# A change to a kernel

A Trainium2 kernel in raw Bass. Each change is traced through the code before it is run; then its result is given, and at the end why.

## The inputs

From the reference program:

~~~python
kernel_name = 'mk_perceiver_d4_seqx_r8_e424c1'
~~~

The reference program's inputs, by name, type and shape:

~~~text
x: float32 [2, 128, 256]
ctx_2048: float32 [2, 2048, 256]
mask_BxS2_ik0: int32 [2, 2048]
mask_Bx1xSxS_fk0: float32 [2, 1, 128, 128]
mask_BxS2_ff1: float32 [2, 2048]
L0_xattn_Wq: float32 [256, 256]
L0_xattn_Wg: float32 [256, 256]
L0_xattn_bg: float32 [256]
L0_xattn_Wkv: float32 [512, 256]
L0_xattn_Wo: float32 [256, 256]
L0_attn_Wq: float32 [256, 256]
L0_attn_bq: float32 [256]
L0_attn_Wk: float32 [256, 256]
L0_attn_bk: float32 [256]
L0_attn_Wv: float32 [256, 256]
L0_attn_bv: float32 [256]
L0_attn_Wo: float32 [256, 256]
L0_attn_bo: float32 [256]
L0_ffn_W1: float32 [1024, 256]
L0_ffn_W2: float32 [256, 1024]
L0_ffn_W3: float32 [1024, 256]
L1_xattn_Wq: float32 [256, 256]
L1_xattn_bq: float32 [256]
L1_xattn_Wk: float32 [256, 256]
L1_xattn_bk: float32 [256]
L1_xattn_Wv: float32 [256, 256]
L1_xattn_bv: float32 [256]
L1_xattn_Wo: float32 [256, 256]
L1_xattn_bo: float32 [256]
L1_xattn_ln_gamma: float32 [256]
L1_xattn_ln_beta: float32 [256]
L1_xattn_residual_scale: float32 []
L1_attn_w_qkv: float32 [256, 6144]
L1_attn_w_o: float32 [2048, 256]
L1_ffn_weight: float32 [256, 256]
L1_ffn_norm_weight: float32 [256]
L2_xattn_Wq: float32 [256, 256]
L2_xattn_Wk: float32 [256, 256]
L2_xattn_Wv: float32 [256, 256]
L2_xattn_Wo: float32 [256, 256]
L2_xattn_gate: float32 [1, 32, 1, 1]
L2_attn_wq_a: float32 [256, 64]
L2_attn_q_a_norm_w: float32 [64]
L2_attn_wq_b: float32 [64, 2048]
L2_attn_wkv_a: float32 [256, 128]
L2_attn_kv_a_norm_w: float32 [64]
L2_attn_wkv_b: float32 [64, 2048]
L2_attn_wo: float32 [1024, 256]
L2_ffn_W_up: float32 [1024, 256]
L2_ffn_b_up: float32 [1024]
L2_ffn_W_down: float32 [128, 1024]
L2_ffn_b_down: float32 [128]
L2_ffn_W_q: float32 [1024, 128]
L2_ffn_keys: float32 [8, 45, 2, 64]
L2_ffn_down_embed: float32 [2048, 128]
L2_ffn_up_embed: float32 [2048, 256]
L3_xattn_Wq: float32 [256, 256]
L3_xattn_bq: float32 [256]
L3_xattn_Wk: float32 [256, 256]
L3_xattn_bk: float32 [256]
L3_xattn_Wv: float32 [256, 256]
L3_xattn_bv: float32 [256]
L3_xattn_Wqf: float32 [64, 16]
L3_xattn_Wkf: float32 [64, 16]
L3_xattn_Wo: float32 [256, 256]
L3_xattn_bo: float32 [256]
L3_attn_Wq: float32 [256, 256]
L3_attn_Wk: float32 [256, 256]
L3_attn_Wv: float32 [256, 256]
L3_attn_Wo: float32 [256, 256]
L3_ffn_gate_w: float32 [256, 64]
L3_ffn_bias: float32 [64]
L3_ffn_w_gate: float32 [64, 256, 96]
L3_ffn_w_up: float32 [64, 256, 96]
L3_ffn_w_down: float32 [64, 96, 256]
L3_ffn_ws_gate: float32 [256, 96]
L3_ffn_ws_up: float32 [256, 96]
L3_ffn_ws_down: float32 [96, 256]
~~~

## The kernel

This version passes the check below. Parts that the changes do not touch are left out, as marked.

~~~python
from contextlib import ExitStack
import numpy as np
import concourse.bass as bass
from concourse import mybir
ALU = mybir.AluOpType
ACT = mybir.ActivationFunctionType
AX = mybir.AxisListType.X
F32 = mybir.dt.float32
BF16 = mybir.dt.bfloat16
I32 = mybir.dt.int32
U32 = mybir.dt.uint32
P = 128
B = 2
D = 256
KC = D // P
T = B * P
S2 = 2048
NT = S2 // P
# ... lines 19 to 44 left out
    keep = 1.0 - ramp
# ... lines 46 to 97 left out
        self.at, n = {}, 0
# ... lines 99 to 107 left out
        self.env, self.nc, self.name = env, env.nc, name
        self.stack, self.sems = ExitStack(), []
    def sb(self, name, shape, dt=F32):
        return self.stack.enter_context(self.nc.sbuf_tensor(f"{self.name}_{name}", shape, dt))
    def bank(self, name):
        return self.stack.enter_context(self.nc.psum_tensor(f"{self.name}_bank_{name}", [P, 512], F32))
    def banks(self, name, n):
        return self.stack.enter_context(self.nc.psum_tensor(f"{self.name}_banks_{name}", [P, n * 512], F32))
    def sem(self, name):
        s = self.nc.alloc_semaphore(f"{self.name}_{name}")
        self.sems.append(s)
        return s
# ... lines 120 to 127 left out
        self.eng, self.sem, self.n = eng, sem, 0
# ... lines 129 to 134 left out
        self.L = L
        self.sum, self.out = L.sb(f"{name}_plus_eps", [P, B]), L.sb(f"{name}_inv_sqrt", [P, B])
        self.s_sum, self.s_out = L.sem(f"{name}_plus_eps_ready"), L.sem(f"{name}_inv_sqrt_ready")
    def vector(self, dve, value, eps):
        self.L.nc.vector.tensor_scalar(self.sum[:, :], value, eps, None, ALU.add).then_inc(self.s_sum, 1)
        dve.wait_ge(self.s_out, 1)
# ... lines 141 to 146 left out
        self.L, self.bank = L, bank
        self.xn = L.sb("xn", [P, B, D])
        self.xT = L.sb("xT", [P, KC, T])
# ... lines 150 to 155 left out
    def vector(self, dve, chain):
        nc, x = self.L.nc, self.L.env.x
        for b in range(B):
            i = nc.vector.bn_stats(self.stats[:, b, :], x[:, b, :])
        chain(i)
        for b in range(B):
            i = nc.vector.bn_aggr(self.mv[:, b, :], self.stats[:, b, :])
        chain(i)
        self.rstd.vector(dve, self.mv[:, :, 1], LN_EPS)
        for b in range(B):
            nc.vector.tensor_scalar(self.xn[:, b, :], x[:, b, :], self.mv[:, b, 0:1], self.rstd.out[:, b:b + 1],
                                    ALU.subtract, ALU.mult).then_inc(self.s_norm, 1)
# ... lines 168 to 176 left out
    nc, ident = L.nc, L.env.const("ident")
# ... lines 178 to 184 left out
    def __init__(self, L, y, bank_t, bank_o, wo, bias=None, ys=B):
        self.L, self.y, self.bank_t, self.bank_o, self.wo, self.bias, self.ys = L, y, bank_t, bank_o, wo, bias, ys
        self.yT = L.sb("yT", [P, KC, T])
        self.s_y = L.sem("y_ready")
# ... lines 189 to 204 left out
    def vector(self, dve, chain):
        nc, x = self.L.nc, self.L.env.x[:, :, :].rearrange("p b d -> p (b d)")
        dve.wait_ge(self.s_out, 1)
        if self.bias is not None:
            xb = self.L.env.x
            chain(nc.vector.tensor_tensor(xb[:, :, :], xb[:, :, :],
                                          self.bias.unsqueeze(1).to_broadcast([P, B, D]), ALU.add))
        chain(nc.vector.tensor_tensor(x, x, self.bank_o[:, :], ALU.add))
def project_T(L, bank, w, xT, n_out=KC, cols=T):
    for m in range(n_out):
        for k in range(KC):
            i = L.nc.tensor.matmul(bank[:, m * cols:(m + 1) * cols], w[:, k, m * P:(m + 1) * P], xT[:, k, :],
                                   start=(k == 0), stop=(k == KC - 1))
    return i
# ... lines 219 to 225 left out
class LinearRead:
    VW = P + 1
    def __init__(self, L, banks, qf, y, ys_scale=None):
        self.L, self.banks, self.qf, self.y = L, banks, qf, y
# ... lines 230 to 233 left out
    def blocks(self, dve, chain, b):
        nc, const = self.L.nc, self.L.env.const
        for c in range(KC):
            at = c * self.VW
# ... lines 238 to 250 left out
    def divide(self, dve, chain, b, eps):
        nc = self.L.nc
        dve.wait_ge(self.s_att, b + 1)
        o = self.banks[b][:, 0:KC * (P + 8)].rearrange("p (c n) -> p c n", c=KC)
        chain(nc.vector.tensor_scalar(self.z[:, b, :].rearrange("p (c h) -> p c h", c=KC), o[:, :, P:P + 8], eps, None, ALU.add))
        chain(nc.vector.reciprocal(self.z[:, b, :], self.z[:, b, :]))
        yb = self.y[:, b, :].rearrange("p (h e) -> p h e", e=16)
        for c in range(KC):
            i = nc.vector.tensor_tensor(yb[:, c * 8:(c + 1) * 8, :], o[:, c, 0:P].rearrange("p (h e) -> p h e", e=16),
                                        self.z[:, b, c * 8:(c + 1) * 8].unsqueeze(2).to_broadcast([P, 8, 16]), ALU.mult)
        return i
# ... lines 262 to 265 left out
def layer_L0X(env):
    L = Layer(env, "L0X")
    nc, w = env.nc, env.weights("L0X")
    wq = w("Wq").rearrange("p (k n) -> p k n", k=KC)
    wg = w("Wg").rearrange("p (k n) -> p k n", k=KC)
    wkv = w("Wkv").rearrange("p (k n) -> p k n", k=KC)
    VW = LinearRead.VW
    bank_x, bank_q, bank_g = L.bank("xT"), L.bank("q"), L.bank("g")
    bank_kv = [L.bank(f"kv{j}") for j in range(3)]
    bank_s = [L.bank(f"summary{b}") for b in range(B)]
    head = Head(L, bank_x)
    y = L.sb("y", [P, B, D])
    tail = Tail(L, y, bank_q, bank_g, w("Wo"))
    qmin, qexp, qf = L.sb("qmin", [P, KC * T]), L.sb("qexp", [P, KC * T]), L.sb("qf", [P, KC, T])
    gate, gexp = L.sb("gate", [P, B, D]), L.sb("gexp", [P, B, D])
    NB = 3
# ... lines 282 to 285 left out
    vo = L.sb("v_ones", [P, NB, KC, VW])
    read = LinearRead(L, bank_s, qf, y)
    s_chain = L.sem("dve_chain")
    s_q, s_g, s_qmin, s_qexp, s_gexp, s_gp = (L.sem(n) for n in
# ... lines 290 to 295 left out
    with L.block() as block:
# ... lines 297 to 300 left out
        def _(pe):
# ... lines 302 to 311 left out
            def summary(i):
                b, t = steps[i]
                pe.wait_ge(s_kf, i + 1)
                for c in range(KC):
                    m = nc.tensor.matmul(bank_s[b][:, c * VW:(c + 1) * VW], kf[:, i % NB, c * P:(c + 1) * P],
                                         vo[:, i % NB, c, :], start=(t == 0 and c == 0), stop=(t == NT - 1),
                                         skip_group_check=True)
# ... lines 319 to 323 left out
            project_T(L, bank_q, wq, head.xT).then_inc(s_q, 1)
            project(L, bank_g, wg, head.xT).then_inc(s_g, 1)
# ... lines 326 to 338 left out
        def _(act):
            def copy_kv(i):
# ... lines 341 to 344 left out
                nc.scalar.activation(vo[:, i % NB, :, 0:P],
                                     bank_kv[i % 3][:, D:2 * D].rearrange("p (c n) -> p c n", c=KC),
                                     ACT.Copy).then_inc(s_raw, 1)
            def exp_k(i):
                act.wait_ge(s_kmin, i + 1)
                nc.scalar.activation(kexp[:, i % NB, :], kmin[:, i % NB, :], ACT.Exp).then_inc(s_kexp, 1)
# ... lines 351 to 353 left out
            nc.scalar.activation(qexp[:, :], qmin[:, :], ACT.Exp).then_inc(s_qexp, 1)
            act.wait_ge(s_gp, 1)
            nc.scalar.activation(gexp[:, :, :], gate[:, :, :], ACT.Exp, scale=-1.0).then_inc(s_gexp, 1)
# ... lines 357 to 362 left out
        def _(dve):
            chain = Chain(dve, s_chain)
            nc.vector.memset(vo[:, :, :, P:VW], 1.0).then_inc(s_ones, 1)
            head.vector(dve, chain)
            dve.wait_ge(s_q, 1)
            nc.vector.tensor_scalar(qmin[:, :], bank_q[:, :], 0.0, None, ALU.min).then_inc(s_qmin, 1)
# ... lines 369 to 386 left out
            def blocks(b):
                dve.wait_ge(s_sum, NT * (b + 1))
# ... lines 389 to 397 left out
            for b in range(B):
                chain(read.divide(dve, chain, b, 1e-6))
                nc.vector.tensor_tensor(y[:, b, :], y[:, b, :], gate[:, b, :], ALU.mult).then_inc(tail.s_y, 1)
# ... lines 401 to 406 left out
def layer_L0A(env):
    L = Layer(env, "L0A")
    nc, w = env.nc, env.weights("L0A")
    wq, wk, wv = (w(n).rearrange("p (k n) -> p k n", k=KC) for n in ("Wq", "Wk", "Wv"))
    VW = LinearRead.VW
    bank_x, bank_q, bank_k, bank_v = L.bank("xT"), L.bank("q"), L.bank("k"), L.bank("v")
    bank_s = [L.bank(f"summary{b}") for b in range(B)]
    head = Head(L, bank_x)
    y = L.sb("y", [P, B, D])
    tail = Tail(L, y, bank_q, bank_k, w("Wo"), bias=w("bo"))
    qf, kf = L.sb("q_feature", [P, KC, T]), L.sb("k_feature", [P, B, D])
    vo = L.sb("v_ones", [P, B, KC, VW])
    read = LinearRead(L, bank_s, qf, y)
    s_chain, s_q, s_k, s_v, s_kv, s_sum = (L.sem(n) for n in
                                           ("dve_chain", "q_done", "k_done", "v_done", "k_and_v_ready", "summary_done"))
    env.prefetch(L, "L0F")
    with L.block() as block:
# ... lines 424 to 427 left out
        def _(pe):
# ... lines 429 to 431 left out
            project(L, bank_k, wk, head.xT).then_inc(s_k, 1)
            project(L, bank_v, wv, head.xT).then_inc(s_v, 1)
            project_T(L, bank_q, wq, head.xT).then_inc(s_q, 1)
# ... lines 435 to 450 left out
        def _(dve):
# ... lines 452 to 454 left out
            dve.wait_ge(s_k, 1)
# ... lines 456 to 459 left out
            dve.wait_ge(s_v, 1)
# ... lines 461 to 464 left out
            dve.wait_ge(s_q, 1)
            for c in range(KC):
                i = nc.vector.tensor_scalar(qf[:, c, :], bank_q[:, c * T:(c + 1) * T], w("bq")[:, c:c + 1], 0.0,
                                            ALU.add, ALU.max)
            chain(i)
            qd = qf[:, :, :].rearrange("p c (b t) -> p (c b) t", b=B)
# ... lines 471 to 474 left out
            for b in range(B):
                read.divide(dve, chain, b, 1e-6).then_inc(tail.s_y, 1)
            tail.vector(dve, chain)
    L.close()
HID = 1024
# ... lines 480 to 483 left out
def layer_L0F(env):
    L = Layer(env, "L0F")
    nc, w = env.nc, env.weights("L0F")
    w1, w3 = (w(n).rearrange("p (k n) -> p k n", k=KC) for n in ("W1", "W3"))
    bank_x, bank_o = L.bank("xT"), L.bank("out")
    bank_g, bank_u = ([L.bank(f"{n}{j}") for j in range(2)] for n in ("gate", "up"))
    bank_w = [L.bank(f"w2_{j}") for j in range(2)]
    head = Head(L, bank_x)
    e, r, h = L.sb("tanh", [P, 2, 512]), L.sb("sig", [P, 2, 512]), L.sb("hidden", [P, HC, T])
    wa, wb = L.sb("w2_a", [P, HC, D]), L.sb("w2_b", [P, HC, D])
    s_chain, s_w, s_wc, s_fly, s_g, s_u, s_e, s_h, s_o = (L.sem(n) for n in (
        "dve_chain", "w2_rows_done", "w2_copied", "butterfly_step", "gate_done", "up_done", "tanh_ready", "hidden_ready", "out_done"))
    JOBS = HC // 2
    env.prefetch(L, "L1X")
    with L.block() as block:
# ... lines 499 to 502 left out
        def _(pe):
            env.wait_weights(pe, "L0F")
            for j in range(JOBS):
                if j >= 2:
                    pe.wait_ge(s_wc, j - 1)
                nc.tensor.matmul(bank_w[j % 2][:, :], env.const("hadamard"), w("W2")[:, j * 512:(j + 1) * 512],
# ... lines 509 to 511 left out
            for j in range(JOBS):
                if j >= 2:
                    pe.wait_ge(s_h, j - 1)
                for wt, bank, s in ((w1, bank_g, s_g), (w3, bank_u, s_u)):
                    for m in range(2):
                        for k in range(KC):
                            at = (2 * j + m) * P
                            i = nc.tensor.matmul(bank[j % 2][:, m * T:(m + 1) * T], wt[:, k, at:at + P], head.xT[:, k, :],
# ... lines 520 to 523 left out
            for b in range(B):
                for m in range(HC):
                    i = nc.tensor.matmul(bank_o[:, b * D:(b + 1) * D], h[:, m, b * P:(b + 1) * P], wb[:, m, :],
                                         start=(m == 0), stop=(m == HC - 1))
            i.then_inc(s_o, 1)
# ... lines 529 to 544 left out
        def _(act):
            for j in range(JOBS):
                act.wait_ge(s_w, j + 1)
                nc.scalar.activation(wa[:, 2 * j:2 * j + 2, :].rearrange("p a d -> p (a d)"), bank_w[j % 2][:, :], ACT.Copy,
                                     scale=0.5 * HID ** -0.5).then_inc(s_wc, 1)
                if j == 1:
                    head.scalar(act)
            for j in range(JOBS):
# ... lines 553 to 555 left out
                nc.scalar.activation(e[:, j % 2, :], bank_g[j % 2][:, :], ACT.Tanh, scale=0.5).then_inc(s_e, 1)
        @block.vector
        def _(dve):
            chain = Chain(dve, s_chain)
# ... lines 560 to 565 left out
                nc.vector.tensor_tensor(h[:, 2 * j:2 * j + 2, :].rearrange("p a t -> p (a t)"), r[:, j % 2, :],
                                        bank_u[j % 2][:, :], ALU.mult).then_inc(s_h, 1)
            dve.wait_ge(s_o, 1)
            x = env.x[:, :, :].rearrange("p b d -> p (b d)")
            chain(nc.vector.tensor_tensor(x, x, bank_o[:, :], ALU.add))
    L.close()
L1X = Fields([("Wq", KC * D), ("Wk", KC * D), ("Wv", KC * D), ("Wo", KC * D), ("bq", KC), ("bk", KC), ("bv", D),
              ("bo", D), ("gamma", D), ("beta", D), ("rs", 1)])
def pack_L1X(i):
    p = "L1_xattn_"
    return [tiles(i[f"{p}W{n}"].T) for n in "qkvo"] + [per_channel(i[p + "bq"]), per_channel(i[p + "bk"])] + \
        [every_row(i[p + n]) for n in ("bv", "bo", "ln_gamma", "ln_beta", "residual_scale")]
EXTRA_L1X = {"L1X_mask": lambda i: i["mask_BxS2_ik0"].reshape(B * NT, P).T}
def layer_L1X(env):
    L = Layer(env, "L1X")
    nc, w = env.nc, env.weights("L1X")
# ... lines 582 to 597 stand in the diff
    NP = 3
    sc, pr = L.sb("clipped", [P, NP, 8 * P]), L.sb("probs", [P, NP, 8 * P])
    oT = L.sb("readT", [P, 4 * P])
    rden = L.sb("inv_den", [P, B, NH])
# ... lines 602 to 614 stand in the diff
        def _(sp):
            sp.dma_start(mask_i[:, :], env.dram["L1X_mask"]).then_inc(s_mask, 16)
# ... lines 617 to 689 stand in the diff
            head.gpsimd(pool)
# ... lines 691 to 762 stand in the diff
                                          w("bo").unsqueeze(1).to_broadcast([P, B, D]), ALU.add))
            chain(nc.vector.tensor_scalar(delta[:, :, :], delta[:, :, :], rs[:, 0:1], None, ALU.mult))
            for b in range(B):
                i = nc.vector.bn_stats(dsq[:, b, :], delta[:, b, :])
            chain(i)
            for b in range(B):
                i = nc.vector.bn_aggr(dmv[:, b, :], dsq[:, b, :])
            chain(i)
            dinv.vector(dve, dmv[:, :, 1], LN_EPS)
            for b in range(B):
                i = nc.vector.tensor_scalar(delta[:, b, :], delta[:, b, :], dmv[:, b, 0:1], dinv.out[:, b:b + 1],
                                            ALU.subtract, ALU.mult)
            chain(i)
            chain(nc.vector.tensor_tensor(delta[:, :, :], delta[:, :, :], w("gamma").unsqueeze(1).to_broadcast([P, B, D]), ALU.mult))
            chain(nc.vector.tensor_tensor(delta[:, :, :], delta[:, :, :], w("beta").unsqueeze(1).to_broadcast([P, B, D]), ALU.add))
            chain(nc.vector.tensor_tensor(env.x[:, :, :], env.x[:, :, :], delta[:, :, :], ALU.add))
    L.close()
HG = 4
NG = 16 // HG
# ... lines 782 to 788 left out
def layer_L1A(env):
    L = Layer(env, "L1A")
    nc, w = env.nc, env.weights("L1A")
    SCALE = P ** -0.5
    bank_x, bank_o = L.bank("xT"), L.bank("out")
    bank_qk = [L.bank(f"qk{j}") for j in range(2)]
    bank_v, bank_c = L.bank("v"), L.bank("colsum")
    bank_s = [L.bank(f"scores{j}") for j in range(2)]
    head = Head(L, bank_x)
# ... lines 798 to 803 left out
    s_load = [L.sem(f"group{g}_loaded") for g in range(1, NG)]
    s_chain, s_qk, s_qkc, s_v, s_vc, s_s, s_nm, s_e, s_pn, s_c, s_val, s_out = (L.sem(n) for n in (
        "dve_chain", "qk_done", "qk_copied", "v_done", "v_copied", "scores_done", "neg_max_ready", "exp_ready",
        "probs_ready", "colsum_done", "values_scaled", "out_done"))
    units = [(g, b) for g in range(NG) for b in range(B)]
    env.prefetch(L, "L1F")
    def wt(g, part, h, k):
        src = w("group0") if g == 0 else more[:, g - 1, :]
        at = ((part * HG + h) * KC + k) * P
        return src[:, at:at + P]
    with L.block() as block:
# ... lines 815 to 820 left out
        def _(pe):
            def project_group(g):
                if g:
                    pe.wait_ge(s_load[g - 1], 16)
                for h in range(HG):
# ... lines 826 to 828 left out
                    for part in range(2):
                        for k in range(KC):
                            i = nc.tensor.matmul(bank_qk[n % 2][:, part * T:(part + 1) * T], wt(g, part, h, k), head.xT[:, k, :],
                                                 start=(k == 0), stop=(k == KC - 1))
                    i.then_inc(s_qk, 1)
                for j in range(HG // 2):
                    n = g * (HG // 2) + j
                    if n >= 1:
                        pe.wait_ge(s_vc, n)
                    for h in range(2):
                        for k in range(KC):
                            i = nc.tensor.matmul(bank_v[:, h * T:(h + 1) * T], wt(g, 2, 2 * j + h, k), head.xT[:, k, :],
                                                 start=(k == 0), stop=(k == KC - 1))
                    i.then_inc(s_v, 1)
            def scores(u):
                g, b = units[u]
                pe.wait_ge(s_qkc, (g + 1) * HG)
                if u >= 2:
                    pe.wait_ge(s_e, u - 1)
                for h in range(HG):
                    i = nc.tensor.matmul(bank_s[u % 2][:, h * P:(h + 1) * P], qk[:, g % 2, h, b * P:(b + 1) * P],
                                         qk[:, g % 2, h, T + b * P:T + (b + 1) * P], start=True, stop=True)
                i.then_inc(s_s, 1)
            def column_sums(u):
# ... lines 853 to 855 left out
                nc.tensor.matmul(bank_c[:, :], env.const("ones"), pn[:, u % 2, :, :].rearrange("p h t -> p (h t)"),
# ... lines 857 to 861 left out
            for g in range(NG):
                for b in range(B):
                    scores(g * B + b)
# ... lines 865 to 878 left out
        def _(act):
            def copy_group(g):
                for h in range(HG):
                    n = g * HG + h
                    act.wait_ge(s_qk, n + 1)
                    if g >= 2 and h == 0:
                        act.wait_ge(s_s, (g - 1) * B)
                    nc.scalar.activation(qk[:, g % 2, h, :], bank_qk[n % 2][:, :], ACT.Copy).then_inc(s_qkc, 1)
            def exps(u):
# ... lines 888 to 890 left out
                for h in range(HG):
                    i = nc.scalar.activation(ex[:, u % 2, h, :], bank_s[u % 2][:, h * P:(h + 1) * P], ACT.Exp,
                                             bias=nmx[:, u % 2, h:h + 1], scale=SCALE, accum_out=rsum[:, u % 2, h:h + 1])
# ... lines 894 to 902 left out
        def _(dve):
            chain = Chain(dve, s_chain)
            head.vector(dve, chain)
            def copy_values(g):
                for j in range(HG // 2):
                    dve.wait_ge(s_v, g * (HG // 2) + j + 1)
                    nc.vector.tensor_copy(vT[:, g % 2, 2 * j:2 * j + 2, :].rearrange("p h t -> p (h t)"),
                                          bank_v[:, :]).then_inc(s_vc, 1)
            def maxima(u):
                dve.wait_ge(s_s, u + 1)
# ... lines 913 to 946 left out
def layer_L1F(env):
    L = Layer(env, "L1F")
    nc, w = env.nc, env.weights("L1F")
    QP, QN, EPS_SCALE = 127.0, -128.0, 1e-5
    bank_x, bank_m, bank_w, bank_o = L.bank("xT"), L.bank("max"), L.bank("wsum"), L.bank("out")
    head = Head(L, bank_x)
# ... lines 953 to 959 left out
    wt, wq = L.sb("w_scaled", [P, KC * D]), L.sb("w_ternary", [P, KC, D], BF16)
    xqT = L.sb("xqT", [P, KC, T], BF16)
    s_chain, s_wabs, s_wsum, s_ms, s_am, s_mT, s_row, s_top, s_xq, s_turn, s_xqT, s_wq, s_out = (L.sem(n) for n in (
# ... lines 963 to 965 left out
    with L.block() as block:
# ... lines 967 to 970 left out
        def _(pe):
            pe.wait_ge(s_wabs, 1)
            nc.tensor.matmul(bank_w[:, 0:1], env.const("ones"), wsum[:, :], start=True, stop=True).then_inc(s_wsum, 1)
            pe.wait_ge(s_am, 1)
            nc.tensor.transpose(bank_m[0:1, 0:P], amax[:, :], env.const("ident")).then_inc(s_mT, 1)
            pe.wait_ge(s_row, 1)
            nc.tensor.matmul(bank_m[:, 0:1], env.const("ones")[0:1, :], row[:, :], start=True, stop=True).then_inc(s_top, 1)
# ... lines 978 to 990 left out
        def _(act):
# ... lines 992 to 994 left out
            nc.scalar.activation(xqT[:, :, :].rearrange("p k t -> p (k t)"), bank_x[:, :], ACT.Copy).then_inc(s_xqT, 1)
# ... lines 996 to 1035 left out
class SmallAttention:
    G = 4
    LOWEST = float(np.finfo(np.float32).min)
    def __init__(self, L, width, bank_s, bank_t, bank_o, mask):
        self.L, self.w, self.HT, self.NH = L, width, P // width, D // width
        self.bank_s, self.bank_t, self.bank_o, self.mask = bank_s, bank_t, bank_o, mask
        self.per = self.NH // self.G
        self.qT, self.kT = L.sb("self_qT", [P, KC, T]), L.sb("self_kT", [P, KC, T])
        self.qd = L.sb("self_q_blocks", [P, KC, self.HT, P])
        self.vo = L.sb("self_v_ones", [P, B, self.NH, width + 1])
        self.e, self.pT = L.sb("self_exp", [P, 2, self.G, P]), L.sb("self_probsT", [P, 2, self.G * P])
        self.mx, self.inv = L.sb("self_max", [P, 2, self.G]), L.sb("self_inv_den", [P, self.NH])
        self.s_qd, self.s_s, self.s_free, self.s_d, self.s_e, self.s_t, self.s_pT, self.s_o, self.s_y = (L.sem(n) for n in (
# ... lines 1049 to 1057 left out
    def tensor(self, pe, b):
        nc, G = self.L.nc, self.G
        def scores(g):
            m = b * self.per + g
            if m >= 2:
                pe.wait_ge(self.s_free, m - 1)
            for h in range(G):
                c, j = divmod(g * G + h, self.HT)
                i = nc.tensor.matmul(self.bank_s[m % 2][:, h * P:(h + 1) * P], self.qd[:, c, j, :],
                                     self.kT[:, c, b * P:(b + 1) * P], start=True, stop=True)
            i.then_inc(self.s_s, 1)
# ... lines 1069 to 1074 left out
                i = nc.tensor.transpose(self.bank_t[m % 2][:, h * P:(h + 1) * P], self.e[:, m % 2, h, :], self.L.env.const("ident"))
            i.then_inc(self.s_t, 1)
        def read(g):
            m = b * self.per + g
            pe.wait_ge(self.s_pT, m + 1)
            for h in range(G):
                at = (g * G + h) * (self.w + 1)
                i = nc.tensor.matmul(self.bank_o[b][:, at:at + self.w + 1], self.pT[:, m % 2, h * P:(h + 1) * P],
                                     self.vo[:, b, g * G + h, :], start=True, stop=True)
            i.then_inc(self.s_o, 1)
# ... lines 1085 to 1107 left out
    def vector(self, dve, chain, b):
        nc, G = self.L.nc, self.G
        for g in range(self.per):
            m = b * self.per + g
            dve.wait_ge(self.s_s, m + 1)
            if m >= 2:
                dve.wait_ge(self.s_t, m - 1)
            s = self.e[:, m % 2, :, :]
            nc.vector.scalar_tensor_tensor(out=s, in0=self.bank_s[m % 2][:, :].rearrange("p (h k) -> p h k", h=G),
                                           scalar=self.w ** -0.5, in1=self.mask(b).unsqueeze(1).to_broadcast([P, G, P]),
                                           op0=ALU.mult, op1=ALU.add).then_inc(self.s_free, 1)
            dve.wait_ge(self.s_free, m + 1)
            chain(nc.vector.tensor_reduce(self.mx[:, m % 2, :], s, AX, ALU.max))
            chain(nc.vector.tensor_scalar(self.mx[:, m % 2, :], self.mx[:, m % 2, :], self.LOWEST, None, ALU.max))
            nc.vector.scalar_tensor_tensor(out=s, in0=s, scalar=self.LOWEST,
                                           in1=self.mx[:, m % 2, :].unsqueeze(2).to_broadcast([P, G, P]),
                                           op0=ALU.max, op1=ALU.subtract).then_inc(self.s_d, 1)
# ... lines 1125 to 1138 left out
def pack_L2X(i):
    wk = i["L2_xattn_Wk"]
# ... lines 1141 to 1143 left out
def layer_L2X(env):
    L = Layer(env, "L2X")
    nc, w = env.nc, env.weights("L2X")
    wq, wk, wkp, wv = (w(n).rearrange("p (k n) -> p k n", k=KC) for n in ("Wq", "Wk", "Wkp", "Wv"))
    NH, HD, NC, NG = 32, 8, 3, 4
    TRIO, HC3 = 3 * P, 12
    VW, SCALE = HD + 1, HD ** -0.5
# ... lines 1151 to 1153 left out
    bank_o = L.bank("read")
    head = Head(L, ring[4])
    y = L.sb("y", [P, B, NC * HC3 * HD])
    tail = Tail(L, y, ring[0], ring[1], w("Wo"))
# ... lines 1158 to 1160 left out
    kT = L.sb("self_kT", [P, NC, B, P])
# ... lines 1162 to 1175 left out
    oT = L.sb("readT", [P, TRIO])
# ... lines 1177 to 1185 left out
     s_sy, s_y) = (L.sem(n) for n in names)
# ... lines 1187 to 1196 left out
        return sum(groups(c) for _, c in stages[:s])
    def heads_read(s, g):
        return sum(width(c, h) for _, c in stages[:s] for h in range(groups(c))) + \
            sum(width(stages[s][1], h) for h in range(g + 1))
    first = [[(j, blk, g) for j in range(3) for blk in range(4) for g in range(groups(c)) if j < width(c, g)] for _, c in stages]
    before = [sum(len(f) for f in first[:s]) for s in range(NSTG + 1)]
# ... lines 1203 to 1207 left out
    at = {}
# ... lines 1209 to 1310 left out
            def read(s, t):
                b, c = stages[s]
                n = s * NT + t
                pe.wait_ge(s_e, done(n + 1))
                if t == 0 and s:
                    pe.wait_ge(s_oc, s)
                for j in range(3):
                    for g in range(groups(c)):
                        if j < width(c, g):
                            h = HC3 * c + 3 * g + j
                            i = nc.tensor.matmul(bank_o[32 * g:32 * g + 32, j * P:(j + 1) * P],
                                                 cvp[:, t, h * VW:h * VW + 32], ex[:, n % NE, g, j * P:(j + 1) * P],
                                                 start=(t == 0 and j == 0), stop=(t == NT - 1), skip_group_check=True)
                            if j == width(c, g) - 1:
                                i.then_inc(s_o, 1)
# ... lines 1326 to 1418 left out
            def copy_read(s):
                act.wait_ge(s_o, done((s + 1) * NT))
                if s:
                    act.wait_ge(s_ot, s)
                nc.scalar.activation(oT[:, :], bank_o[:, 0:TRIO], ACT.Copy).then_inc(s_oc, 1)
# ... lines 1424 to 1505 left out
            def divide(s):
                b, c = stages[s]
                iv = inv[:, :].rearrange("p (g j) -> p g j", g=NG)
                yc = y[:, b, HC3 * HD * c:HC3 * HD * (c + 1)]
                dve.wait_ge(s_sot, s + 1)
                o = bank_of(s_sy, s + 1)[:, :].rearrange("p (g j e) -> p g j e", g=NG, e=32)[:, :, 0:3, :]
                chain(nc.vector.reciprocal(iv, o[:, :, :, HD]))
                nc.vector.tensor_tensor(yc.rearrange("p (g j e) -> p g j e", g=NG, e=HD), o[:, :, :, 0:HD],
                                        iv.unsqueeze(3).to_broadcast([P, NG, 3, HD]), ALU.mult).then_inc(s_sy, 1)
                dve.wait_ge(s_sy, s + 1)
                dve.wait_ge(s_ot, s + 1)
                o = bank_of(s_y, s + 1)[:, 0:TRIO].rearrange("p (j g e) -> p g j e", g=NG, e=32)
                chain(nc.vector.reciprocal(iv, o[:, :, :, HD]))
                chain(nc.vector.tensor_tensor(inv[:, :], inv[:, :], tg[:, HC3 * c:HC3 * (c + 1)], ALU.mult))
                nc.vector.tensor_tensor(ya[:, :].rearrange("p (g j e) -> p g j e", g=NG, e=HD), o[:, :, :, 0:HD],
                                        iv.unsqueeze(3).to_broadcast([P, NG, 3, HD]), ALU.mult).then_inc(s_y, 1)
                dve.wait_ge(s_y, s + 1)
                i = nc.vector.tensor_tensor(yc, yc, ya[:, :], ALU.add)
                if c == NC - 1:
                    i.then_inc(tail.s_y, 1)
                    dve.wait_ge(tail.s_y, b + 1)
                else:
                    chain(i)
# ... lines 1529 to 1603 left out
NK, RH, TOP, EMB = 45, 8, 8, P + D
# ... lines 1605 to 1616 left out
def layer_L2F(env):
    L = Layer(env, "L2F")
# ... lines 1619 to 1621 left out
    bank_p, (bank_x, bank_h) = ([pr[:, j * 512:(j + 1) * 512] for j in range(2)] for pr in pair)
    bank_n = L.bank("h")
    bank_s = [L.bank(f"sim{j}") for j in range(3)]
    head = Head(L, bank_x)
# ... lines 1626 to 1631 left out
    qT = beside_gather(2, 0, RH * T).rearrange("p (j t) -> p j t", j=RH)
# ... lines 1633 to 1635 left out
    pairs = L.sb("pair_scores", [P, B, RH, TOP, TOP])
# ... lines 1637 to 1653 left out
    M = Layer(env, "L3X")
    w3 = env.weights("L3X")
    wq3, wk3, wv3 = (w3(n).rearrange("p (k n) -> p k n", k=KC) for n in ("Wq", "Wk", "Wv"))
    NH, VW, NPAIR = 16, VW3, 8
    bank_k, bank_v, bank_kv = bank_n, bank_s[2], bank_s[0:2]
# ... lines 1659 to 1664 left out
    kT = M.sb("kT", [P, 2, KC, 512])
    NB = 3
    kf, vo = M.sb("k_features", [P, NB, 2, KC, 4 * FD]), M.sb("v_ones", [P, NB, NH * VW + 32 - VW])
# ... lines 1668 to 1788 left out
                    i = nc.tensor.transpose(bank_v[:, at:at + P], kvT[:, b, half * P:(half + 1) * P], env.const("ident"))
# ... lines 1790 to 2023 left out
def layer_L2A(env):
    L = Layer(env, "L2A")
    nc, w = env.nc, env.weights("L2A")
    wa = w("Wa").rearrange("p (k n) -> p k n", k=KC)
    SCALE, G = P ** -0.5, 4
    bank_x, bank_a, bank_v, bank_o = L.bank("xT"), L.bank("latent"), L.bank("v"), L.bank("out")
    bank_p = [L.bank(f"proj{j}") for j in range(2)]
    bank_s = [L.bank(f"scores{j}") for j in range(2)]
    head = Head(L, bank_x)
# ... lines 2033 to 2038 left out
    qT, kT = L.sb("qT", [P, NH2, T]), L.sb("kT", [P, NH2, T])
# ... lines 2040 to 2044 left out
    oT = L.sb("readT", [P, NH2 // 2, T])
# ... lines 2046 to 2049 left out
     s_o, s_oc, s_out) = (L.sem(n) for n in names)
    NU = NH2 // G * B
    units = [(b, g) for b in range(B) for g in range(NH2 // G)]
    NJ = NH2 // 2
# ... lines 2054 to 2066 left out
                nc.tensor.transpose(bank_x[0:LAT, b * P:(b + 1) * P], nq[:, b, :], env.const("ident"))
                i = nc.tensor.transpose(bank_x[:, T + b * P:T + (b + 1) * P], nk[:, b, :], env.const("ident"))
# ... lines 2069 to 2101 left out
            def scores(n):
                b, g = units[n]
                if n >= 2:
                    pe.wait_ge(s_e, n - 1)
                for u in range(G):
                    h = g * G + u
                    i = nc.tensor.matmul(bank_s[n % 2][:, u * P:(u + 1) * P], qT[:, h, b * P:(b + 1) * P],
                                         kT[:, h, b * P:(b + 1) * P], start=True, stop=True)
                i.then_inc(s_s, 1)
# ... lines 2111 to 2115 left out
                    i = nc.tensor.transpose(bank_p[n % 2][:, u * P:(u + 1) * P], pn[:, n % 2, u, :], env.const("ident"))
                i.then_inc(s_t, 1)
            def read(n):
                b, g = units[n]
                pe.wait_ge(s_pT, n + 1)
                if n:
                    pe.wait_ge(s_oc, n)
                for u in range(G):
                    h, lo = g * G + u, (u % 2) * LAT
                    i = nc.tensor.matmul(bank_x[lo:lo + LAT, (u // 2) * P:(u // 2 + 1) * P], v[:, b, h * LAT:(h + 1) * LAT],
                                         pT[:, n % 2, u * P:(u + 1) * P], start=True, stop=True)
                i.then_inc(s_o, 1)
# ... lines 2128 to 2138 left out
                    i = nc.tensor.matmul(bank_o[:, b * D:(b + 1) * D], oT[:, j, b * P:(b + 1) * P], w("Wo")[:, j * D:(j + 1) * D],
                                         start=(j == 0), stop=(j == NH2 // 2 - 1))
# ... lines 2141 to 2231 left out
            def copy_read(n):
                b, g = units[n]
                dve.wait_ge(s_o, n + 1)
                nc.vector.tensor_copy(oT[:, 2 * g:2 * g + 2, b * P:(b + 1) * P],
                                      bank_x[:, 0:2 * P].rearrange("p (j t) -> p j t", j=2)).then_inc(s_oc, 1)
# ... lines 2237 to 2252 left out
    L = Layer(env, "L3A")
    nc, w = env.nc, env.weights("L3A")
    wq, wk, wv = (w(n).rearrange("p (k n) -> p k n", k=KC) for n in ("Wq", "Wk", "Wv"))
    bank_x, bank_v = L.bank("xT"), L.bank("v")
    bank_s, bank_t, bank_o = ([L.bank(f"{n}{j}") for j in range(2)] for n in ("scores", "turn", "read"))
    head = Head(L, bank_x)
    y = L.sb("y", [P, B, D])
    tail = Tail(L, y, bank_x, bank_v, w("Wo"))
    at = SmallAttention(L, 16, bank_s, bank_t, bank_o, lambda b: env.const("causal"))
    s_chain, s_q, s_k, s_v, s_kc, s_vc = (L.sem(n) for n in ("dve_chain", "q_done", "k_done", "v_done", "k_copied", "v_copied"))
# ... lines 2263 to 2310 left out
NEXP, FE, EG, NGROUP = 64, 96, 8, 8
# ... lines 2312 to 2328 left out
def layer_L3F(env):
    L = Layer(env, "L3F")
    nc, w = env.nc, env.weights("L3F")
    wr = w("gate_w").rearrange("p (k n) -> p k n", k=KC)
    bank_x, bank_r, bank_y = L.bank("xT_and_turn1"), L.bank("router_and_turn0"), L.bank("y")
    bank_g, bank_u = ([L.bank(f"{n}{j}") for j in range(2)] for n in ("gate", "up"))
    bank_t = [bank_r, bank_x]
    head = Head(L, bank_x)
    NR = 5
    ring = L.sb("expert_weights", [P, NR, JOBW])
    sc, sb, t64 = L.sb("scores", [P, B, NEXP]), L.sb("biased", [P, B, NEXP]), L.sb("masked", [P, B, NEXP])
# ... lines 2340 to 2342 left out
    NB = 3
# ... lines 2344 to 2348 left out
    (s_chain, s_r, s_re, s_sel, s_rank, s_g, s_u, s_e, s_gu, s_uu, s_h, s_t, s_hT, s_y) = (L.sem(n) for n in names)
# ... lines 2350 to 2388 left out
                    i = nc.tensor.transpose(bank_t[n % 2][0:FE, 0:P], h[:, n % NB, 0:FE], env.const("ident"))
                else:
                    for m in range(HJ // P):
                        i = nc.tensor.transpose(bank_t[n % 2][:, m * P:(m + 1) * P], h[:, n % NB, m * P:(m + 1) * P], env.const("ident"))
# ... lines 2393 to 2411 left out
                i = nc.tensor.matmul(o, env.const("before"), sel[:, b, :], start=True, stop=(b == 0))
# ... lines 2413 to 2452 left out
            chain(nc.vector.tensor_tensor(sb[:, :, :], sc[:, :, :], w("bias").unsqueeze(1).to_broadcast([P, B, NEXP]), ALU.add))
# ... lines 2454 to 2516 left out
class Env:
    def __init__(self, nc, stack, dram, const_fields):
# ... lines 2519 to 2525 left out
        self.s_w = {n: stack.enter_context(nc.semaphore(f"weights_{n}_loaded")) for n in self.order if n in PACKED}
        self.s_out = stack.enter_context(nc.semaphore("out_stored"))
        self.next = None
    order = ORDER
    def const(self, name):
        return self.cf.view(self.consts, name)
    def ctx(self, k, b, t):
        q, r = t // 4, t % 4
        return self.ctxT[:, b, q, k, r * P:(r + 1) * P]
    def ctx4(self, k, b, q):
        return self.ctxT[:, b, q, k, :]
    def wait_context(self, eng, b, t):
        if t % 4 == 0:
            eng.wait_ge(self.s_ctx[b * 4 + t // 4], 16)
# ... lines 2540 to 2544 left out
    def wait_weights(self, eng, name):
        eng.wait_ge(self.s_w[name], 16)
# ... lines 2547 to 2602 left out
~~~

## The check

Each version is built for the chip and then run in the instruction-level simulator with its race detector on. The run must end, and the outputs must be finite and agree with the reference within bounds. A version can fail by a data race, a semaphore race, a deadlock, NaN or inf, wrong values, a read of memory that it has not written, or a refusal by the build. The simulator fills memory that was never written with NaN and refuses most reads of bytes that still belong to an earlier tile.

## Change 1, to the kernel above

~~~diff
--- before.py
+++ after.py
@@ -582,16 +582,16 @@
     wq, wk, wv = (w(n).rearrange("p (k n) -> p k n", k=KC) for n in ("Wq", "Wk", "Wv"))
     NH, HD, CLIP = 16, 16, 50.0
     VW = HD + 1
-    bank_x = L.bank("xT")
-    bank_p = [L.bank(f"proj{j}") for j in range(2)]
-    pair_s = [L.banks(f"scores{j}", 2) for j in range(2)]
-    bank_o = L.bank("read")
+    NPAIR = 3
+    pair_s = [L.banks(f"scores{j}", 2) for j in range(NPAIR)]
+    bank_p, bank_o = L.bank("proj"), L.bank("read")
+    bank_q, bank_v, bank_x = (pair_s[j][:, 0:512] for j in range(NPAIR))
     head = Head(L, bank_x)
     y = L.sb("y", [P, B, D])
-    tail = Tail(L, y, bank_x, bank_p[0], w("Wo"))
+    tail = Tail(L, y, bank_q, bank_v, w("Wo"))
     qT = L.sb("qT", [P, KC, T])
     qd = L.sb("q_blocks", [P, KC, B, 8, P])
-    kT = L.sb("kT", [P, 2, KC, S2])
+    kT = L.sb("kT", [P, B, KC, S2])
     vop = L.sb("v_ones", [P, NT, NH * VW + 32 - VW])
     vo = vop[:, :, 0:NH * VW].rearrange("p t (h e) -> p t h e", e=VW)
     mask_i, keep, drop = L.sb("mask_int", [P, B * NT], I32), L.sb("keep", [P, B * NT]), L.sb("drop", [P, B * NT])
@@ -602,13 +602,18 @@
     delta, dsq = L.sb("delta", [P, B, D]), L.sb("delta_stats", [P, B, 6])
     dmv, rs = L.sb("delta_mv", [P, B, 2]), L.sb("res_scale", [P, 1])
     dinv = InvSqrt(L, "delta_var")
-    (s_chain, s_mask, s_q, s_qd, s_k, s_kc, s_v, s_vc, s_s, s_cl, s_p, s_o, s_keep, s_oc, s_ot) = (L.sem(n) for n in (
+    (s_chain, s_mask, s_q, s_qd, s_k, s_kc, s_v, s_vc, s_cl, s_p, s_o, s_keep, s_oc, s_ot) = (L.sem(n) for n in (
         "dve_chain", "mask_loaded", "q_done", "q_blocks_ready", "k_done", "k_copied", "v_done", "v_copied",
-        "scores_done", "clipped_ready", "probs_ready", "read_step", "mask_ready", "readT_copied", "read_turned"))
-    pairs = [(b, t, c) for b in range(B) for t in range(NT) for c in range(KC)]
-    per = len(pairs) // B
+        "clipped_ready", "probs_ready", "read_step", "mask_ready", "readT_copied", "read_turned"))
+    s_s = [L.sem(f"scores_done_half{half}") for half in range(2)]
     NJ = 4 * KC
     NV = NT // 2
+    TILES = B * NT
+    HALVES = 2 * TILES
+    per = 2 * NT
+    k_step = {2 * j: j for j in range(NJ)}
+    v_step = {2 * j + 5: j for j in range(NV)}
+    TURN = 2 * NV + 5
     env.prefetch(L, "L1A")
     with L.block() as block:
         @block.sync
@@ -617,73 +622,100 @@
             env.issue_prefetch(sp)
         @block.tensor
         def _(pe):
-            def projections(b):
-                for j in range(NJ):
-                    q, c = j // KC, j % KC
-                    env.wait_context(pe, b, 4 * q)
-                    n = b * NJ + j
-                    if n >= 1:
-                        pe.wait_ge(s_kc, n)
+            def project_k(b, j):
+                q, c = j // KC, j % KC
+                env.wait_context(pe, b, 4 * q)
+                if b * NJ + j:
+                    pe.wait_ge(s_kc, b * NJ + j)
+                for k in range(KC):
+                    i = nc.tensor.matmul(bank_p[:, :], wk[:, k, c * P:(c + 1) * P], env.ctx4(k, b, q),
+                                         start=(k == 0), stop=(k == KC - 1))
+                i.then_inc(s_k, 1)
+            def project_v(b, j):
+                bank = bank_p if b else bank_v
+                env.wait_context(pe, b, 2 * j // 4 * 4)
+                if b * NV + j:
+                    pe.wait_ge(s_vc, b * NV + j)
+                for u in range(2):
                     for k in range(KC):
-                        i = nc.tensor.matmul(bank_p[0][:, :], wk[:, k, c * P:(c + 1) * P], env.ctx4(k, b, q),
+                        i = nc.tensor.matmul(bank[:, u * D:(u + 1) * D], env.ctx(k, b, 2 * j + u), wv[:, k, :],
                                              start=(k == 0), stop=(k == KC - 1))
-                    i.then_inc(s_k, 1)
-                    n = b * NV + j
-                    if n >= 1:
-                        pe.wait_ge(s_vc, n)
-                    for u in range(2):
-                        for k in range(KC):
-                            i = nc.tensor.matmul(bank_p[1][:, u * D:(u + 1) * D], env.ctx(k, b, 2 * j + u), wv[:, k, :],
-                                                 start=(k == 0), stop=(k == KC - 1))
-                    i.then_inc(s_v, 1)
+                i.then_inc(s_v, 1)
             def scores(n):
-                b, t, c = pairs[n]
-                if n >= 2:
-                    pe.wait_ge(s_cl, n - 1)
-                for half in range(2):
-                    lo = 64 * half
-                    rhs = qd[lo:lo + 64, c, b, 4 * half:4 * half + 4, :].rearrange("p h t -> p (h t)")
-                    i = nc.tensor.matmul(pair_s[n % 2][:, half * 512:(half + 1) * 512],
-                                         kT[lo:lo + 64, b % 2, c, t * P:(t + 1) * P], rhs, start=True, stop=True)
-                    i.then_inc(s_s, 1)
-            def read(n):
-                b, t, c = pairs[n]
-                pe.wait_ge(s_p, n + 1)
-                if b and n == b * per:
-                    pe.wait_ge(s_ot, b)
-                for h in range(8 * c, 8 * c + 8):
-                    tile, col = h % 4, h // 4 * P
-                    i = nc.tensor.matmul(bank_o[32 * tile:32 * tile + 32, col:col + P], vop[:, t, h * VW:h * VW + 32],
-                                         pr[:, n % NP, (h % 8) * P:(h % 8 + 1) * P],
-                                         start=(t == 0 and h < 4), stop=(t == NT - 1), skip_group_check=True)
-                    if h % 8 >= 4:
-                        i.then_inc(s_o, 1)
+                b, t = divmod(n, NT)
+                if n:
+                    pe.wait_ge(s_cl, 2 * n - 1)
+                for c in range(KC):
+                    for r in range(4):
+                        lo, at = 32 * r, (r % 2) * 512 + c * 2 * P
+                        rhs = qd[lo:lo + 32, c, b, 2 * r:2 * r + 2, :].rearrange("p h t -> p (h t)")
+                        i = nc.tensor.matmul(pair_s[(2 * n + r // 2) % NPAIR][:, at:at + 2 * P],
+                                             kT[lo:lo + 32, b, c, t * P:(t + 1) * P], rhs, start=True, stop=True)
+                        if c == KC - 1:
+                            i.then_inc(s_s[r // 2], 1)
+            def read(u):
+                b, t, half = u // per, u % per // 2, u % 2
+                pe.wait_ge(s_p, u + 1)
+                if half == 0 and t % 2 == 0:
+                    pe.wait_ge(s_vc, b * NV + t // 2 + 1)
+                if b and u == b * per:
+                    pe.wait_ge(s_oc, b)
+                for c in range(KC):
+                    for j in range(4):
+                        h, at = 8 * c + 4 * half + j, j // 2 * 512 + c * 2 * P + j % 2 * P
+                        col = (2 * c + half) * P
+                        i = nc.tensor.matmul(bank_o[32 * j:32 * j + 32, col:col + P], vop[:, t, h * VW:h * VW + 32],
+                                             pr[:, u % NP, at:at + P],
+                                             start=(t == 0 and half == 0 and c == 0), stop=(t == NT - 1), skip_group_check=True)
+                        if c == KC - 1:
+                            i.then_inc(s_o, 1)
             def turn_read(b):
                 pe.wait_ge(s_oc, b + 1)
+                if b:
+                    pe.wait_ge(tail.s_y, b)
                 for j in range(4):
-                    i = nc.tensor.transpose(bank_p[b][:, j * P:(j + 1) * P], oT[:, j * P:(j + 1) * P], env.const("ident"))
+                    i = nc.tensor.transpose(bank_p[:, j * P:(j + 1) * P], oT[:, j * P:(j + 1) * P], env.const("ident"))
                 i.then_inc(s_ot, 1)
             env.wait_weights(pe, "L1X")
+            project_k(0, 0)
+            project_v(0, 0)
+            project_k(0, 1)
             head.tensor(pe)
+            project_k(0, 2)
             pe.wait_ge(head.s_xT, 1)
-            project_T(L, pair_s[0][:, 0:512], wq, head.xT).then_inc(s_q, 1)
-            projections(0)
+            project_T(L, bank_q, wq, head.xT).then_inc(s_q, 1)
+            project_v(0, 1)
+            for j in range(3, 7):
+                project_k(0, j)
+            for j in range(2, 5):
+                project_v(0, j)
+            project_k(0, 7)
+            for j in range(5, NV):
+                project_v(0, j)
             pe.wait_ge(s_qd, 1)
-            for b in range(B):
-                if b:
-                    projections(b)
-                    pe.wait_ge(s_kc, (b + 1) * NJ)
-                    turn_read(b - 1)
-                pe.wait_ge(s_kc, (b + 1) * NJ)
-                pe.wait_ge(s_vc, (b + 1) * NV)
-                first = b * per
-                for n in range(first, first + per):
-                    scores(n)
-                    if n >= first + 2:
-                        read(n - 2)
-                read(first + per - 2)
-                read(first + per - 1)
-            turn_read(B - 1)
+            pe.wait_ge(s_vc, NV)
+            for n in range(TILES):
+                if n % NT == 0:
+                    pe.wait_ge(s_kc, (n // NT + 1) * NJ)
+                scores(n)
+                if n >= 2:
+                    read(2 * n - 3)
+                if n in k_step:
+                    if n - 1 in v_step:
+                        pe.wait_ge(s_vc, NV + v_step[n - 1] + 1)
+                    project_k(1, k_step[n])
+                if n in v_step:
+                    if n - 1 in k_step:
+                        pe.wait_ge(s_kc, NJ + k_step[n - 1] + 1)
+                    project_v(1, v_step[n])
+                if n == TURN:
+                    pe.wait_ge(s_vc, B * NV)
+                    turn_read(0)
+                if n:
+                    read(2 * n - 2)
+            for u in range(HALVES - 3, HALVES):
+                read(u)
+            turn_read(1)
             tail.tensor(pe)
         @block.gpsimd
         def _(pool):
@@ -691,72 +723,88 @@
             dinv.gpsimd(pool)
         @block.scalar
         def _(act):
+            def copy_k(b, j):
+                q, c = j // KC, j % KC
+                act.wait_ge(s_k, b * NJ + j + 1)
+                nc.scalar.activation(kT[:, b, c, q * 512:(q + 1) * 512], bank_p[:, :], ACT.Identity,
+                                     bias=w("bk")[:, c:c + 1]).then_inc(s_kc, 1)
+            def copy_read(b):
+                act.wait_ge(s_o, 4 * (b + 1) * per)
+                if b:
+                    act.wait_ge(s_ot, b)
+                nc.scalar.activation(oT[:, :], bank_o[:, :], ACT.Copy).then_inc(s_oc, 1)
+            env.wait_weights(act, "L1X")
+            copy_k(0, 0)
+            copy_k(0, 1)
             head.scalar(act)
-            env.wait_weights(act, "L1X")
-            for b in range(B):
-                for j in range(NJ):
-                    q, c = j // KC, j % KC
-                    act.wait_ge(s_k, b * NJ + j + 1)
-                    nc.scalar.activation(kT[:, b % 2, c, q * 512:(q + 1) * 512], bank_p[0][:, :], ACT.Identity,
-                                         bias=w("bk")[:, c:c + 1]).then_inc(s_kc, 1)
-                if b == 0:
-                    act.wait_ge(s_keep, 1)
-                for n in range(b * per, (b + 1) * per):
-                    _, t, c = pairs[n]
-                    act.wait_ge(s_cl, n + 1)
-                    if n >= NP:
-                        act.wait_ge(s_o, 4 * (n - NP + 1))
-                    col = b * NT + t
-                    nc.scalar.activation(pr[:, n % NP, :], sc[:, n % NP, :], ACT.Exp, bias=drop[:, col:col + 1],
-                                         scale=keep[:, col:col + 1]).then_inc(s_p, 1)
-                act.wait_ge(s_o, 4 * (b + 1) * per)
-                nc.scalar.activation(oT[:, :], bank_o[:, :], ACT.Copy).then_inc(s_oc, 1)
+            for j in range(2, NJ):
+                copy_k(0, j)
+            act.wait_ge(s_keep, 1)
+            for u in range(HALVES):
+                n, half = divmod(u, 2)
+                act.wait_ge(s_cl, u + 1)
+                if u >= NP:
+                    act.wait_ge(s_o, 4 * (u - NP + 1))
+                nc.scalar.activation(pr[:, u % NP, :], sc[:, u % NP, :], ACT.Exp, bias=drop[:, n:n + 1],
+                                     scale=keep[:, n:n + 1]).then_inc(s_p, 1)
+                if half == 0 and n in k_step:
+                    copy_k(1, k_step[n])
+                if u == per + 1:
+                    copy_read(0)
+            copy_read(1)
             tail.scalar(act)
         @block.vector
         def _(dve):
             chain = Chain(dve, s_chain)
+            head.vector(dve, chain)
             chain(nc.vector.memset(vop[:, :, :], 1.0))
+            env.wait_weights(dve, "L1X")
+            bv = w("bv").rearrange("p (h e) -> p h e", h=NH).unsqueeze(1).to_broadcast([P, 2, NH, HD])
+            def add_v(b, j):
+                dve.wait_ge(s_v, b * NV + j + 1)
+                if b:
+                    dve.wait_ge(s_o, 4 * (4 * j + 4))
+                nc.vector.tensor_tensor(vo[:, 2 * j:2 * j + 2, :, 0:HD],
+                                        (bank_p if b else bank_v)[:, :].rearrange("p (t h e) -> p t h e", t=2, h=NH), bv,
+                                        ALU.add).then_inc(s_vc, 1)
+            add_v(0, 0)
             dve.wait_ge(s_mask, 16)
             chain(nc.vector.tensor_copy(drop[:, :], mask_i[:, :]))
             chain(nc.vector.tensor_scalar(keep[:, :], drop[:, :], 0.5, None, ALU.is_gt))
             nc.vector.tensor_scalar(drop[:, :], keep[:, :], -1.0, CLIP, ALU.add, ALU.mult).then_inc(s_keep, 1)
-            head.vector(dve, chain)
-            env.wait_weights(dve, "L1X")
             dve.wait_ge(s_q, 1)
             for c in range(KC):
-                i = nc.vector.tensor_scalar(qT[:, c, :], pair_s[0][:, c * T:(c + 1) * T], w("bq")[:, c:c + 1], HD ** -0.5,
+                i = nc.vector.tensor_scalar(qT[:, c, :], bank_q[:, c * T:(c + 1) * T], w("bq")[:, c:c + 1], HD ** -0.5,
                                             ALU.add, ALU.mult)
             chain(i)
+            add_v(0, 1)
             for c in range(KC):
                 for b in range(B):
                     i = nc.vector.tensor_tensor(qd[:, c, b, :, :], qT[:, c, b * P:(b + 1) * P].unsqueeze(1).to_broadcast([P, 8, P]),
                                                 env.const("head16").unsqueeze(2).to_broadcast([P, 8, P]), ALU.mult)
             i.then_inc(s_qd, 1)
-            bv = w("bv").rearrange("p (h e) -> p h e", h=NH).unsqueeze(1).to_broadcast([P, 2, NH, HD])
+            for j in range(2, NV):
+                add_v(0, j)
             def divide(b):
                 dve.wait_ge(s_ot, b + 1)
-                o = bank_p[b][:, :].rearrange("p (h e) -> p h e", e=32)
+                o = bank_p[:, :].rearrange("p (h e) -> p h e", e=32)
                 chain(nc.vector.tensor_scalar(rden[:, b, :], o[:, :, HD], 1e-8, None, ALU.add))
                 chain(nc.vector.reciprocal(rden[:, b, :], rden[:, b, :]))
                 nc.vector.tensor_tensor(y[:, b, :].rearrange("p (h e) -> p h e", h=NH), o[:, :, 0:HD],
                                         rden[:, b, :].unsqueeze(2).to_broadcast([P, NH, HD]), ALU.mult).then_inc(tail.s_y, 1)
-            for b in range(B):
-                for j in range(NV):
-                    dve.wait_ge(s_v, b * NV + j + 1)
-                    if b and j == 0:
-                        dve.wait_ge(s_o, 4 * b * per)
-                    nc.vector.tensor_tensor(vo[:, 2 * j:2 * j + 2, :, 0:HD],
-                                            bank_p[1][:, :].rearrange("p (t h e) -> p t h e", t=2, h=NH), bv,
-                                            ALU.add).then_inc(s_vc, 1)
-                if b:
-                    divide(b - 1)
-                for n in range(b * per, (b + 1) * per):
-                    dve.wait_ge(s_s, 2 * (n + 1))
-                    if n >= NP:
-                        dve.wait_ge(s_p, n - NP + 1)
-                    nc.vector.tensor_scalar(sc[:, n % NP, :], pair_s[n % 2][:, :], CLIP, -CLIP, ALU.min,
+            for n in range(TILES):
+                for half in range(2):
+                    u = 2 * n + half
+                    dve.wait_ge(s_s[half], 2 * (n + 1))
+                    if u >= NP:
+                        dve.wait_ge(s_p, u - NP + 1)
+                    nc.vector.tensor_scalar(sc[:, u % NP, :], pair_s[u % NPAIR][:, :], CLIP, -CLIP, ALU.min,
                                             ALU.max).then_inc(s_cl, 1)
-            divide(B - 1)
+                if n in v_step:
+                    add_v(1, v_step[n])
+                if n == TURN:
+                    divide(0)
+            divide(1)
             chain(nc.vector.tensor_scalar(rs[:, :], w("rs"), 0.0, 0.3, ALU.max, ALU.min))
             dve.wait_ge(tail.s_out, 1)
             chain(nc.vector.tensor_tensor(delta[:, :, :], tail.bank_o[:, :].rearrange("p (b n) -> p b n", b=B),
~~~

### Trace

1. Hunks in order.
   - Setup: `pair_s` becomes three two-bank tensors. `bank_p` is one bank. `bank_q`, `bank_v`, `bank_x` become views of bank 0 in each pair. `kT` is indexed by `B`.
   - Semaphores: `s_s` becomes a list of two. Constants are `TILES`=32, `HALVES`=64, `per`=32, NJ=8, NV=8, `TURN`=21, `k_step`={0,2..14}, `v_step`={5,7..19}.
   - PE: most of the second batch's projections are interleaved with batch 0. Scores use four 32-row tiles, and reads go per half unit.
   - ACT: `copy_k`, `copy_read`, exps per half.
   - DVE: `add_v`, clips per half, `divide(0)` inside the loop.

2. PSUM space: 3x2 + `bank_p` + `bank_o` = 8 banks, exactly the eight that exist. `kT` keeps its size, since `B` is 2. The views are access patterns, sliced again with `[:, :]`; `layer_L2F` already passes such a view to `Head`.

3. Start-up. PE: `project_k(0,0)`, `project_v(0,0)`, then `project_k(0,1)` waiting s_kc>=1. ACT runs `copy_k(0,0)` and `copy_k(0,1)` before `head.scalar`, so neither needs the head. PE then issues `head.tensor`, and `project_k(0,2)` waits s_kc>=2, which is reached before `head.scalar`. DVE does `head.vector` first, then the chained memset, then `add_v(0,0)`; PE's `project_v(0,1)` waits s_vc>=1, and DVE's route to it needs only PE work already issued. DVE later waits s_q, whose matmuls precede `project_v(0,1)`. There is no cycle. The bodies of `Head` are left out.

4. Do the views collide with scores? `scores(0)` writes pairs 0 and 1. Pair 0 held Q, read before `s_qd`; pair 1 held V, and PE waits `s_vc >= 8`. Pair 2 held xT; PE waited `head.s_xT` before `project_T`, and first writes it as scores in n=1.

5. Score ring. Unit u uses pair u%3. `scores(n)` overwrites units 2n-3 and 2n-2, needing s_cl>=2n-1; the code has `pe.wait_ge(s_cl, 2 * n - 1)`. For n=1 that is 1 (unit 0 clipped, pair 0 reused by unit 3). For n=31 it is 61. The pair still being clipped, unit 2n-1, is the third one. Exact.

6. Are two row tiles ever aimed at one bank together? at=(r%2)*512+c*256 and the pair is chosen by r//2, so r=0..3 go to four different banks. Both c values for one r are the same row tile, one after the other. The Trainium skill's page on PSUM makes different row tiles in one bank the hazard, and within one `scores(n)` this layout avoids it. The c=1 start clears only bits of its bank; each score group is a single matmul, so c=0 data stays. The row start 96 is among the positions 0/32/64/96 that the TensorE page of the Trainium skill lists.

7. `s_s` counts. Each half gets two increments per n, on the c=1 matmul of each row tile; DVE waits 2(n+1). Could n+1 fill in for n? For half 0, `scores(n+1)` waits until unit 2n is clipped. For half 1, increments of n+1 may exist before DVE's wait for n, but the Trainium skill's TensorE page has MATMULs finishing in program order, so the count is met by n's own pair first.

8. Indices. Row tile r holds partitions 32r..32r+31, heads 2r and 2r+1 of 16 rows: matches `2 * r:2 * r + 2`. Read head h=8c+4half+j looks at j//2*512+c*256+j%2*128, which is where r=2half+j//2 put it. The output column block 2c+half and quadrant j give, after the transpose, slot 4(2c+half)+j=h. `divide` therefore sees heads in order.

9. Accumulation in `bank_o`. Start is set at t=0, half=0, c=0 for each j: one clear per quadrant. Blocks 128, 256 and 384 then find clear bits and overwrite at t=0, and add afterwards. Batch 1 restarts at u=32 after `s_oc >= 1`, so `copy_read(0)` is over. Correct.

10. `sc` and `pr` with NP=3. Clip u waits s_p>=u-2, exp u waits s_o>=4(u-2), four increments per read. Read order: n=1 gives 0; n=2 gives 1,2; n=31 gives 59,60; tail 61..63. All 64 appear once. `scores(n)` needs clip 2n-2, hence exp 2n-5, hence reads to 2n-8; reads to 2n-4 are issued. Read 2n-2 needs exp 2n-2, hence reads to 2n-5: issued.

11. `bank_p` sharing. n=0: `project_k(1,0)` waits s_kc>=8. n=5: `project_v(1,0)` waits s_kc>=11, i.e. `copy_k(1,2)`, issued on ACT after exp 8; exp 8 needs reads through 5 and clip 8, both available. n=6: `project_k(1,3)` waits s_vc>=9, from `add_v(1,0)` after clip 11, which needs exp 8 and s_o>=16. n=15: waits s_kc>=16. n=17, 19: the last user was V, and s_vc>=14, 15 covers it. Nothing circular appears.

12. `vop` rewritten while batch 0 reads? `add_v(1,j)` waits `4 * (4 * j + 4)`: reads through u=4j+3, the last half of tile 2j+1. For j=7 that is 128, all of batch 0. The 32-wide window stays inside one t. Batch 1's `read` at t=2j waits s_vc>=9+j; odd t follows it.

13. The turn. ACT's `copy_read(0)` after exp 33 waits s_o>=128; read 31 is issued in n=17 before read 32, which waits s_oc. Exp 33 needs reads to 30, issued in n=16. At n=21 PE waits s_vc>=16 and s_oc>=1, then turns into `bank_p`; DVE's `divide(0)` follows clip 43, which needs exp 40 and `scores(21)`: both precede. `turn_read(1)` waits tail.s_y>=1, so `bank_p` has been read; `copy_read(1)` waits s_ot>=1, protecting `oT`. PE scores of batch 1 wait s_kc>=16, from `copy_k(1,7)` at n=14.

14. `tail` on pairs 0 and 1: `turn_read(1)` needs s_oc>=2, hence all reads, exps and clips, so those banks are idle. `divide(1)` reads `bank_p`, a different bank.

15. No fault was found. The riskiest new access is the shared `bank_p` between K, V and the turn, closed by the cross waits on `s_kc` and `s_vc` and by `pe.wait_ge(s_vc, B * NV)`. A residual risk is the builder's treatment of 32-row tiles at partition 96. A pass is expected.

Verdict before the run: it passes the check (chance of passing: 87 in 100).

### Result

The version passed the check. It also gave the right result on a Trainium2 chip.

## Why change 1 passed

A near version deadlocked:

~~~text
DeadlockException: Deadlock detected!
simulate(): machine quiescent with 10 timeline(s) still parked — deadlock:
  Core 0: ACT is stuck at I-2393 (EventSemaphore, just before kernel.py:734): L1X_read_step (Sem143) is 248 and must be >= 256. Everything found on this core that adds to it has run; PE I-2140 (Matmult, kernel.py:667) is the last in program order.
  Core 0: SP is stuck at I-2703 (EventSemaphore, just after kernel.py:2597): barrier_Pool_Activation_PE_DVE_SP_release (Sem97) is 0 and must be >= 1. PL I-2706 (EventSemaphore, just before kernel.py:124) would add 4, but comes 4 instructions after I-2162, where PL is stuck; 16 more instructions would add to it.
[cut]
~~~

From that version to this one:

~~~diff
--- before.py
+++ after.py
@@ -714,5 +714,6 @@
                 if n:
                     read(2 * n - 2)
-            read(HALVES - 1)
+            for u in range(HALVES - 3, HALVES):
+                read(u)
             turn_read(1)
             tail.tensor(pe)
~~~

The place easiest to break is the drain of the software pipeline. In trip n the loop issues `read(2 * n - 3)` and `read(2 * n - 2)`, so at n=31 it ends with units 59 and 60. Units 61, 62 and 63 are left to `for u in range(HALVES - 3, HALVES):`. Each read adds four to `s_o`, so 64 reads give 256, which is what `copy_read(1)` asks for in `act.wait_ge(s_o, 4 * (b + 1) * per)`, with per=32.

The near version had only `read(HALVES - 1)`. Units 0 to 60 plus 63 are 62 reads, or 248. The message says exactly this: `L1X_read_step` "is 248 and must be >= 256", with everything that adds to it already run. Exp 63 needs only `s_o` at 244, which reads 0 to 60 supply, so ACT gets through all the exps and stops at the final copy. PE then needs `s_oc` at 2 in `turn_read(1)`, which never comes.

The rule that decides, from the code: the reads issued must supply the total that is awaited. The slot and bank waits also hold. `pe.wait_ge(s_cl, 2 * n - 1)` covers the reused score pairs, and the cross waits on `s_kc` and `s_vc` order the K and V users of `bank_p`.

The trace in hindsight. Step 10 decided it: "Read order: n=1 gives 0; n=2 gives 1,2; n=31 gives 59,60; tail 61..63. All 64 appear once." Recounted, that holds, and it is the count the near version breaks. Steps 3 and 4 rest in part on the left-out bodies of `Head`, and step 3 says so. The result settles the doubt in step 15 about 32-row tiles at partition 96: the build accepted them, and the chip gave the right result. The bank spread in step 6 and the head mapping in step 8 also agree with the correct run on the chip.

To carry over. When a loop is re-pipelined so that reads trail the scores by a few units, list the units issued in the first trip, the last trip and the drain, and check that each appears once and that their increments add up to the final wait.
